# A change to a kernel

A Trainium2 kernel in raw Bass. Each change is traced through the code before it is run; then its result is given, and at the end why.

## The inputs

From the reference program:

~~~python
kernel_name = 'mk_xattn_ffn_d2_seqx_r4_2d2a1c'
~~~

The reference program's inputs, by name, type and shape:

~~~text
x: float32 [8, 256, 256]
ctx_1024: float32 [8, 256, 256]
L0_xattn_igate_w: float32 [8, 768]
L0_xattn_igate_b: float32 [8]
L0_xattn_fgate_w: float32 [8, 768]
L0_xattn_fgate_b: float32 [8]
L0_xattn_norm_w: float32 [256]
L0_ffn_Wg: float32 [256, 32]
L0_ffn_W1: float32 [32, 256, 128]
L0_ffn_W2: float32 [32, 128, 256]
L0_ffn_W3: float32 [32, 256, 128]
L0_ffn_Ws1: float32 [256, 256]
L0_ffn_Ws2: float32 [256, 256]
L0_ffn_Ws3: float32 [256, 256]
L1_xattn_pe: float32 [512, 64]
L1_xattn_W_in: float32 [256, 256]
L1_xattn_b_in: float32 [256]
L1_xattn_g_ln: float32 [256]
L1_xattn_beta_ln: float32 [256]
L1_xattn_Wp1: float32 [64, 320]
L1_xattn_bp1: float32 [320]
L1_xattn_Wp2: float32 [320, 256]
L1_xattn_bp2: float32 [256]
L1_xattn_a: float32 [1]
L1_xattn_g1: float32 [256]
L1_xattn_be1: float32 [256]
L1_xattn_W1a: float32 [256, 512]
L1_xattn_b1a: float32 [512]
L1_xattn_W1b: float32 [512, 256]
L1_xattn_b1b: float32 [256]
L1_xattn_g2: float32 [256]
L1_xattn_be2: float32 [256]
L1_xattn_W2a: float32 [256, 512]
L1_xattn_b2a: float32 [512]
L1_xattn_W2b: float32 [512, 256]
L1_xattn_b2b: float32 [256]
L1_ffn_w_router: float32 [256, 8]
L1_ffn_w_gating: float32 [256, 8]
L1_ffn_w_gate: float32 [8, 256, 1024]
L1_ffn_w_up: float32 [8, 256, 1024]
L1_ffn_w_down: float32 [8, 1024, 256]
~~~

## The kernel

This version passes the check below. Parts that the changes do not touch are left out, as marked.

~~~python
import concourse.bass as bass
from concourse import mybir
from contextlib import ExitStack
F32 = mybir.dt.float32
F32R = mybir.dt.float32r
BF16 = mybir.dt.bfloat16
U32 = mybir.dt.uint32
I32 = mybir.dt.int32
ALU = mybir.AluOpType
ACT = mybir.ActivationFunctionType
AXX = mybir.AxisListType.X
P = 128
B, SEQ, D = 8, 256, 256
NT = B * SEQ // P
# ... lines 15 to 17 left out
E1 = 8
FT = 96
BLK = 512
# ... lines 21 to 23 left out
U_FA, U_FB, U_L1 = 1, 3, 5
N_L1 = 32
TILES = B * SEQ * TOPK // P + E0
PAIRS = TILES // 2
EW = 3 * D
# ... lines 29 to 32 left out
PLAIN = 32
M_FA = 4
M_L1 = M_FA + 8
FIRST = 8
BLOCKS = (("A", 0), ("A", 1), ("B", 0), ("A", 2), ("B", 1), ("A", 3), ("B", 2), ("B", 3))
TURNS = (("A", 0), ("A", 1), ("B", 0), ("A", 2), ("B", 1), ("A", 3), ("L", 0), ("B", 2), ("B", 3), ("L", 1), ("L", 2), ("L", 3))
YG = 6
def build(nc, dram, out_d):
    ctx = ExitStack()
    with ctx:
        base = (nc.sbuf_base + 63) // 64 * 64
        ctx.enter_context(nc.sbuf_tensor("arena", [P, ARENA], mybir.dt.uint8))
        top = [base]
        start, end = {}, {}
        def at(name, shape, dt=F32, off=None):
            n = 2 if dt == BF16 else 4
            for s in shape[1:]:
                n *= s
            n = (n + 63) // 64 * 64
            if off is None:
                off = top[0]
                top[0] += n
            start[name], end[name] = off, off + n
            return nc.alloc_sbuf_tensor_at(name, shape, dt, offset=off)
# ... lines 57 to 59 left out
        xn = at("xn", [P, NT, D])
        xTH = at("xTH", [P, 2, NT * P], F32R)
        xTL = at("xTL", [P, 2, NT * P], F32R)
# ... lines 63 to 70 left out
        ident = at("ident", [P, P])
        bcv = at("bcv", [P, 7, D])
        cols = at("cols", [P, 19])
        sc0 = at("sc0", [P, NT, E0])
        sc1 = at("sc1", [P, NT, E0])
        sc2 = at("sc2", [P, NT, E0])
        sc3 = at("sc3", [P, NT, E0])
        selm = at("selm", [P, NT, E0], BF16)
        cw2 = at("cw2", [P, NT, 16])
        st = at("st", [P, NT, 6])
        mv = at("mv", [P, NT, 2])
# ... lines 82 to 85 left out
        sm = at("sm", [P, NT, 2])
        sm2 = at("sm2", [P, NT])
# ... lines 88 to 100 left out
        words = at("words", [1, PAIRS + 4], I32)
        ptab = at("ptab", [1, E0], I32)
        zcol = at("zcol", [P, 1])
        tri = at("tri", [P, 2, P], BF16)
        wg0 = at("wg0", [P, 2, E0])
# ... lines 106 to 113 stand in the diff
        gwt = at("gwt", [P, 6, 16])
        gbias = at("gbias", [P, 1])
# ... lines 116 to 125 left out
        eS = at("eS", [P, 3, EW])
# ... lines 127 to 150 left out
        fH = at("fH", [P, 2, 2, BLK], F32R, start["eS"])
        fL0 = at("fL0", [P, 2, BLK], F32R, end["xnL"])
        fL1 = at("fL1", [P, 2, BLK], F32R, start["sg"])
        bT = at("bT", [P, 2, D], F32R, start["bcv"])
        oT = at("oT", [P, P], F32R, start["tri"])
        bf = at("bf", [P, 2, D], F32R, start["sc1"])
        bh = at("bh", [P, 2, D], F32, start["sc3"])
        vA = at("vA", [P, 2, NT], F32, start["sc2"])
# ... lines 159 to 166 stand in the diff
        xl = at("xl", [P, 4, 2, D], F32, start["ya"])
        yo = at("yo", [P, 4, 2, D], F32, end["xl"])
# ... lines 169 to 171 left out
        rh = at("rh", [P, 2, 2, P], F32, end["rs_"])
        cmpt = at("cmpt", [1, TILES, E0], F32, start["dcw"])
        upf = at("upf", [1, PAIRS + 4], F32, end["cmpt"])
        downf = at("downf", [1, PAIRS + 4], F32, end["upf"])
        downw = at("downw", [1, PAIRS + 4], I32, end["downf"])
        lgT = at("lgT", [E0, NT * P], F32, start["vext"])
        yg = at("yg", [P, 4, TOPK, D], F32, start["vext"])
        assert end["yg"] <= end["vext"]
        zn = at("zn", [P, B, 2, D], F32, start["ya"])
        Zs = at("Zs", [P, 2, 4, 512], F32, start["wS"])
# ... lines 182 to 203 left out
        ps = ctx.enter_context(nc.psum_tensor("ps", [P, 8, 512], F32))
        def sem(name):
            return ctx.enter_context(nc.semaphore(name))
# ... lines 207 to 222 left out
        id2_done = sem("id2_done")
# ... lines 224 to 265 left out
        xT_copied = sem("xT_copied")
        xT_high = sem("xT_high")
        xT_low = sem("xT_low")
# ... lines 269 to 271 left out
        logits_done = sem("logits_done")
        shifted_done = sem("shifted_done")
        exp_done = sem("exp_done")
        chosen_done = sem("chosen_done")
        counts_done = sem("counts_done")
# ... lines 277 to 286 stand in the diff
        residual_added = sem("residual_added")
        xs_d = nc.dram_tensor("slots_in", (TILES * P, D), F32, kind="Internal").ap()
# ... lines 289 to 322 left out
        evac_done = sem("evac_done")
        block = ctx.enter_context(nc.Block())
# ... lines 325 to 334 left out
        def f32(ap):
            return ap.bitcast(F32)
# ... lines 337 to 343 left out
        def _(sp):
            xv = dram["x"].rearrange("b (h p) d -> p (b h) d", p=P)
            cv = dram["ctx"].rearrange("b (h p) d -> p (b h) d", p=P)
            sp.dma_start(ident[:, :], dram["ident"]).then_inc(const_loaded, 16)
            sp.dma_start(x[:, :, :], xv).then_inc(x_loaded, 16)
            sp.dma_start(cx[:, :, :], cv).then_inc(ctx_loaded, 16)
            for t, n in ((gwt, "gw"), (gbias, "gbias"), (maskT, "maskT"), (bcv, "bcv"), (cols, "cols"), (iot, "iot"), (tilen, "tilen"),
                         (tri, "tri"), (wg0, "wg0"), (wg1, "wg1"), (alog, "alog"), (nl, "nl")):
                sp.dma_start(t[tuple(slice(None) for _ in t.shape)], dram[n]).then_inc(const_loaded, 16)
# ... lines 353 to 388 left out
        def _(dve):
            steps = [0]
            def link(ins):
                steps[0] += 1
                ins.then_inc(dve_step, 1)
                dve.wait_ge(dve_step, steps[0])
# ... lines 395 to 564 left out
            def bc(ap, k):
                return ap.unsqueeze(2).to_broadcast([P, NT, k])
# ... lines 567 to 674 left out
            dve.wait_ge(evac_done, 4 * M_FA)
            def tile_low(q, b):
                dve.wait_ge(tT_high, q + 1)
                wait(dve, tU_done, q - 1)
                dve.tensor_tensor(hL[:, b, :], ps[:, b, :], f32(hH[:, b, :]), ALU.subtract).then_inc(tT_low, 1)
# ... lines 680 to 684 left out
            def hidden_low(q, b):
                dve.wait_ge(tH_high, q + 1)
                wait(dve, tile_done, pairs_done(q - 1))
                dve.tensor_tensor(rhL[:, b, :, :], ps[:, 4 + b, 0:D].rearrange("p (t c) -> p t c", t=2), f32(rhH[:, b, :, :]),
                                  ALU.subtract).then_inc(tH_low, 1)
# ... lines 690 to 715 left out
            def turn(kind, g):
                return TURNS.index((kind, g))
            def combine(n):
                dve.wait_ge(gathered[n % YG], 64 * (n // YG + 1))
                for k in range(TOPK):
                    last = dve.scalar_tensor_tensor(x[:, n, :], slot_rows(n)[:, k, :], wk[:, n, k:k + 1], x[:, n, :], ALU.mult, ALU.add)
# ... lines 722 to 728 stand in the diff
                statistics(ya if kind == "B" else x, g)
                for n in range(4 * g, 4 * g + 4):
# ... lines 731 to 754 stand in the diff
                dve.wait_ge(silu_done, n + 1)
                dve.tensor_tensor(hL[:, n % 2, :], hF[:, n % 2, :], f32(hH[:, n % 2, :]), ALU.subtract).then_inc(h_low, 1)
            def block_out(kind, g):
                pos = BLOCKS.index((kind, g))
# ... lines 759 to 761 left out
                for t in range(4):
                    n = 4 * g + t
                    acc = ps[:, 4 + 2 * (pos % 2) + t // 2, (t % 2) * D:(t % 2 + 1) * D]
                    if kind == "A":
                        dve.scalar_tensor_tensor(ya[:, n, :], x[:, n, :], scl[:, 0, n:n + 1], acc, ALU.mult, ALU.add).then_inc(evac_done, 1)
                    else:
                        dve.tensor_tensor(x[:, n, :], acc, x[:, n, :], ALU.add).then_inc(evac_done, 1)
                dve.wait_ge(evac_done, 4 * (M_FA + pos + 1))
            def gated(g):
                for n in range(4 * g, 4 * g + 4):
                    dve.scalar_tensor_tensor(ya[:, n, :], ya[:, n, :], ofs[:, 0, n:n + 1], dcw[:, n, :], ALU.add, ALU.mult).then_inc(block_added, 1)
                dve.wait_ge(block_added, 4 * g + 4)
            def weight_low(kind, i):
                raw, high, low, gain = {"A": (rawA[:, i, :, :], blocks(wH, 1 - i, True), blocks(wL, 1 - i, True), 0),
                                        "B": (blocks(wS, 1 - i, True), fH[:, i, :, :], (fL0, fL1)[i], 4)}[kind]
                dve.wait_ge(w_high, 1 + 2 * "AB".index(kind) + i + 1)
# ... lines 778 to 780 left out
                dve.tensor_tensor(low[:, 1, :], raw[:, 1, :], f32(high[:, 1, :]), ALU.subtract).then_inc(w_low, 1)
# ... lines 782 to 785 left out
            dve.tensor_tensor(oT[:, :], ident[:, 0:1].to_broadcast([P, P]), ident[:, 1:2].to_broadcast([P, P]), ALU.add).then_inc(bias_ready, 1)
# ... lines 787 to 793 left out
            dve.wait_ge(bias_moved, 1)
# ... lines 795 to 801 stand in the diff
            combine(5)
            ffn_low("A", 0, 0)
            combine(6)
# ... lines 805 to 817 stand in the diff
            combine(8)
            ffn_low("A", 1, 2)
            ffn_low("A", 1, 3)
            turned_low("B", 0)
            combine(9)
            block_out("A", 1)
            ffn_low("B", 0, 0)
# ... lines 825 to 838 stand in the diff
            combine(13)
            block_out("B", 0)
            ffn_low("A", 2, 2)
            ffn_low("A", 2, 3)
            turned_low("B", 1)
            combine(14)
# ... lines 845 to 911 stand in the diff
                dve.wait_ge(silu_done, n + 1)
                dve.tensor_tensor(hF[:, b, :], sg[:, b, :], ps[:, 2 + b, :], ALU.mult).then_inc(mul_done, 1)
                dve.wait_ge(mul_done, n + 1 - PLAIN)
                wait(dve, down_done, n - 1)
                dve.tensor_copy(hH[:, b, :], hF[:, b, :]).then_inc(h_high, 1)
            def expert_low(it, local):
                n, b = it * 16 + (8 * U_L1 + local), local % 2
                dve.wait_ge(h_high, n + 1 - PLAIN)
                dve.tensor_tensor(hL[:, b, :], hF[:, b, :], f32(hH[:, b, :]), ALU.subtract).then_inc(h_low, 1)
            def mixed(it, pair, half):
                m = it * 8 + (M_L1 + pair)
                dve.wait_ge(down_done, it * 16 + (8 * U_L1 + 2 * pair + 2))
                wait(dve, evac_done, m * 4 - 12)
                for t in (2 * half, 2 * half + 1):
                    tile = pair % 4 * 4 + t
                    acc = ps[:, 4 + 2 * (pair % 2) + t // 2, (t % 2) * D:(t % 2) * D + D]
                    dve.scalar_tensor_tensor(x[:, tile, :], acc, cw2[:, tile, bass.ds(it, 1)], x[:, tile, :],
                                             ALU.mult, ALU.add).then_inc(evac_done, 1)
            def body(it, first=False):
                for local in range(16):
                    expert_step(it, local)
                    if local >= 3:
                        mixed(it, (local - 3) // 2, (local - 3) % 2)
# ... lines 935 to 940 stand in the diff
            for part in range(13, 16):
                mixed(N_L1 // 2 - 1, part // 2, part % 2)
        @block.scalar
        def _(act):
# ... lines 945 to 953 left out
            def mix_copy(j, dst):
                act.wait_ge(mixT_done, j + 1)
                act.activation(dst, ps[:, j % 4, :], ACT.Identity).then_inc(mixT_copied, 1)
# ... lines 957 to 963 left out
            act.activation(rg[:, :], ps[:, 4, 0:256], ACT.Identity, bias=gbias[:, :]).then_inc(gates_copied, 1)
            act.wait_ge(negabs_done, 1)
            act.activation(r2[64:, :], r1[64:, :], ACT.Exp).then_inc(softplus_done, 1)
# ... lines 967 to 973 left out
            act.activation(eE[:, :, :], rT[:, :, 64:128], ACT.Exp).then_inc(rowsT_copied, 1)
# ... lines 975 to 979 left out
            for i in range(B * NH):
# ... lines 981 to 983 left out
                act.activation(Dm[:, i % 2, 256:384], ps[:, 2 + i % 2, 256:384], ACT.Exp, bias=aT[:, 1, i:i + 1]).then_inc(decay_done, 1)
# ... lines 985 to 990 left out
            act.activation(rstd[:, :, :, :], rstd[:, :, :, :], ACT.Exp, scale=-0.5).then_inc(head_rstd, 1)
            act.activation(ea[:, :], alog[:, :], ACT.Exp).then_inc(window_done, 1)
            act.wait_ge(window_done, 1)
            act.activation(wnd[:, :], nl[:, :], ACT.Exp, scale=ea[:, :]).then_inc(window_done, 1)
# ... lines 995 to 1018 left out
            def copy_logits(q, width):
                for g in range(4):
                    act.wait_ge(logitsT_done, 4 * q + g + 1)
                    act.activation(lgT[0:width, g * 512:(g + 1) * 512], ps[0:width, 4 + g, :], ACT.Copy).then_inc(logitsT_copied, 1)
            def split_high(u, slot, loaded, plain=False):
                act.wait_ge(stage_loaded[slot], loaded)
                wait(act, down_done, (u - 1) * 8)
                act.activation(blocks(wH, slot, plain), blocks(wS, slot, plain), ACT.Copy).then_inc(w_high, 1)
            def silu(n, b, muls):
                wait(act, mul_done, n - 1 - muls)
                act.wait_ge(up_done, n + 1)
                act.activation(sg[:, b, :], ps[:, b, :], ACT.Silu).then_inc(silu_done, 1)
# ... lines 1031 to 1084 left out
            act.wait_ge(evac_done, 4 * M_FA)
# ... lines 1086 to 1110 left out
            def normalise(kind, g):
                src, dst = {"A": (x, xnA), "B": (ya, xnB), "L": (x, xnL)}[kind]
                j = 1 + "ABL".index(kind)
                act.wait_ge(scaled[kind], g + 1)
                if g:
                    act.wait_ge(xT_done, 8 + 2 * TURNS.index((kind, g - 1)) + 2)
                for t in range(4):
# ... lines 1118 to 1128 stand in the diff
                act.wait_ge(up_done, n + 1)
                wait_low(act, n - 1)
                act.activation(hF[:, n % 2, :], ps[:, n % 2, :], ACT.Silu, bias=cb[:, col:col + 1])
                act.wait_ge(down_done, n - 1)
                act.activation(hH[:, n % 2, :], ps[:, n % 2, :], ACT.Silu, bias=cb[:, col:col + 1]).then_inc(silu_done, 1)
            def weight_high(kind, i):
                raw, high, gain = {"A": (rawA[:, i, :, :], blocks(wH, 1 - i, True), 0),
                                   "B": (blocks(wS, 1 - i, True), fH[:, i, :, :], 4)}[kind]
# ... lines 1137 to 1185 left out
            turned("B", 2)
            ffn_silu("B", 2, 0)
            ffn_silu("B", 2, 1)
            normalise("B", 3)
# ... lines 1190 to 1220 stand in the diff
            def link(ins):
                steps[0] += 1
                ins.then_inc(pool_step, 1)
                pool.wait_ge(pool_step, steps[0])
# ... lines 1225 to 1234 left out
            pool.tensor_tensor(id2[:, :], ident[:, 0:64], ident[:, 64:128], ALU.add).then_inc(id2_done, 1)
            pool.wait_ge(id2_done, 1)
# ... lines 1237 to 1249 left out
            for b in range(B):
# ... lines 1251 to 1253 left out
                pool.tensor_tensor(hc, hN[:, b % 2, :].rearrange("p (g d) -> p g d", d=DH), rows_of(mean[:, b % 2, :, :]),
                                   ALU.subtract).then_inc(head_centred, 1)
# ... lines 1256 to 1263 left out
            def low_parts(r, groups=range(4)):
                for j in range(2 * groups[0], 2 * groups[-1] + 2):
                    g, c = j // 2, j % 2
                    pool.wait_ge(xT_high, 8 * r + j + 1)
                    pool.tensor_tensor(xTL[:, c, g * 512:(g + 1) * 512], tF[:, j % 2, :],
                                       f32(xTH[:, c, g * 512:(g + 1) * 512]), ALU.subtract).then_inc(xT_low, 1)
            def add_bias(r, which, g):
                pool.wait_ge(norm_done, NT * (r + 1) + 4 * g + 4)
                t = ya[:, 4 * g:4 * g + 4, :]
                pool.tensor_tensor(t, t, bcv[:, which:which + 1, :].to_broadcast([P, 4, D]), ALU.add).then_inc(bias_added, 1)
            def split_low(u, slot, plain=False):
                pool.wait_ge(w_high, u + 1)
                pool.tensor_tensor(blocks(wL, slot, plain), blocks(wS, slot, plain), f32(blocks(wH, slot, plain)),
                                   ALU.subtract).then_inc(w_low, 1)
            def low(n, b):
                pool.wait_ge(h_high, n + 1)
                pool.tensor_tensor(hL[:, b, :], hF[:, b, :], f32(hH[:, b, :]), ALU.subtract).then_inc(h_low, 1)
            def split_expert(e):
# ... lines 1282 to 1285 left out
                pool.tensor_tensor(high, eS[:, e % 3, :], zcol[:, :].to_broadcast([P, EW]), ALU.add).then_inc(ew_high, 1)
                pool.wait_ge(ew_high, e + 1)
                pool.tensor_tensor(low_, eS[:, e % 3, :], f32(high), ALU.subtract).then_inc(ew_ready, 1)
            low_parts(0)
            pool.wait_ge(w_high, 1)
            pool.tensor_tensor(sL[:, :], sS[:, :], f32(sH[:, :]), ALU.subtract).then_inc(w_low, 1)
# ... lines 1292 to 1303 left out
            pool.wait_ge(evac_done, 4 * M_FA)
# ... lines 1305 to 1312 left out
            def gather(n):
                wait(pool, combined, n - YG + 1)
                for k in range(TOPK):
# ... lines 1316 to 1359 stand in the diff
                if not last:
                    split_low(it * 2 + (U_L1 + 2), 1)
            with pool.Fori(0, N_L1 // 2 - 1) as it:
                experts(it, False)
# ... lines 1364 to 1369 stand in the diff
                src, g, c = (cx, xn)[j // 8], j % 8 // 2, j % 2
                wait(pe, mixT_copied, j - 3)
                if src is xn:
                    pe.wait_ge(norm_done, 4 * g + 4)
                for t in range(4):
                    last = pe.transpose(ps[:, j % 4, t * P:(t + 1) * P], src[:, 4 * g + t, c * P:(c + 1) * P], ident[:, :])
# ... lines 1376 to 1378 left out
            for b in range(B):
                for k in range(4):
# ... lines 1381 to 1390 stand in the diff
            def scores(i):
# ... lines 1392 to 1402 left out
                pe.matmul(ps[:, 2 + i % 2, 256:384], sel[:, i, :], MHL[:, P:SEQ], start=False, stop=True,
                          skip_group_check=True).then_inc(arg_done, 1)
# ... lines 1405 to 1422 left out
            for k in range(3):
# ... lines 1424 to 1429 stand in the diff
                first = 256 * (lt % 2) + lt // 2
                for k in range(3):
                    rows = P if k < 2 else 64
# ... lines 1433 to 1438 stand in the diff
                    for k in range(2):
# ... lines 1440 to 1445 stand in the diff
                    for k in range(2):
                        last = pe.matmul(ps[:, b, r * D:(r + 1) * D], kT[:, k, b * SEQ + r:(b + 1) * SEQ:2], Win[:, k, :],
# ... lines 1448 to 1453 stand in the diff
                    if j >= 4:
                        pe.wait_ge(xT_copied, 8 * r + j - 3)
                    pe.wait_ge(norm_done, NT * (r + 1) + 4 * g + 4)
                    for t in range(4):
                        last = pe.transpose(ps[:, j % 4, t * P:(t + 1) * P], xn[:, 4 * g + t, c * P:(c + 1) * P], ident[:, :])
                    last.then_inc(xT_done, 1)
            def logits(r, q, gH, gL, width):
                pe.wait_ge(gate_split, 1)
                for g in range(4):
                    pe.wait_ge(xT_low, 8 * r + 2 * g + 2)
                    i = 0
                    for k in range(2):
                        for a, w in ((xTH, gH), (xTL, gH), (xTH, gL)):
                            last = pe.matmul(ps[0:width, 4 + g, :], w[:, k, :], a[:, k, g * 512:(g + 1) * 512],
                                             start=i == 0, stop=i == 5)
                            i += 1
                    last.then_inc(logitsT_done, 1)
                pe.wait_ge(logitsT_copied, 4 * (q + 1))
                for n in range(NT):
                    last = pe.transpose(ps[:, 4, n * width:(n + 1) * width], lgT[0:width, n * P:(n + 1) * P],
                                        ident[0:width, 0:width])
                last.then_inc(logits_done, 1)
# ... lines 1476 to 1493 left out
            def down(n, local, m, slot, pair, opens, closes):
                c, b = local % 2, local % 2
                wait_low(pe, n + 1)
                if opens:
                    wait(pe, evac_done, (m - 1) * 4)
                for t in range(4):
                    o = ps[:, 4 + 2 * pair + t // 2, (t % 2) * D:(t % 2 + 1) * D]
                    col = 2 * BLK + c * D
                    for q, (h, w, s) in enumerate(((hH, wH, sH), (hL, wH, sH), (hH, wL, sL))):
                        last = pe.matmul(o, h[:, b, t * P:(t + 1) * P], piece(w, s, slot, col, D),
                                         start=(opens and t % 2 == 0 and q == 0), stop=(closes and q == 2), skip_group_check=True)
                last.then_inc(down_done, 1)
            transposes(0)
            logits(0, 0, wg0H, wg0L, E0)
            pe.wait_ge(chosen_done, 1)
# ... lines 1509 to 1514 stand in the diff
                    up(i, i, 0, None, 0)
# ... lines 1516 to 1543 left out
            pe.wait_ge(evac_done, 4 * M_FA)
# ... lines 1545 to 1600 left out
            for it in range(PAIRS // 4):
                v = ahead
                for j in range(4):
# ... lines 1604 to 1610 left out
                    hidden_transpose(q, j % 2)
# ... lines 1612 to 1625 stand in the diff
                if c == 0:
                    pe.wait_ge(xT_low, 8 + 2 * TURNS.index((kind, g)) + 2)
# ... lines 1628 to 1640 left out
            def ffn_down(kind, g, c):
# ... lines 1642 to 1644 left out
                if c == 0:
                    pe.wait_ge(evac_done, 4 * (M_FA + pos - 1))
# ... lines 1647 to 1652 left out
                for t in range(4):
# ... lines 1654 to 1656 left out
                    for q, (h, w) in enumerate(((hH, high), (hL, high), (hH, low))):
                        last = pe.matmul(o, h[:, n % 2, t * P:(t + 1) * P], w, start=False, stop=(c == 3 and q == 2),
                                         skip_group_check=True)
# ... lines 1660 to 1670 left out
            def block(kind, g, following, between=None):
                ffn_up(kind, g, 0)
                ffn_up(kind, g, 1)
                if between:
                    turn(*between)
                ffn_up(kind, g, 2)
                ffn_down(kind, g, 0)
                ffn_up(kind, g, 3)
                ffn_down(kind, g, 1)
                if following:
                    turn(*following)
                ffn_down(kind, g, 2)
                ffn_down(kind, g, 3)
            pe.wait_ge(first_loaded, 32)
            column_bias("A", [rawA[:, 0, :, :], rawA[:, 1, :, :]], 2)
# ... lines 1686 to 1707 stand in the diff
                down(it * 16 + (8 * U_L1 + local), local, it * 8 + (M_L1 + local // 2), 1 - local // 8, local // 2 % 2,
                     local % 2 == 0, local % 2 == 1)
            def experts(it, last):
                for local in range(16):
                    if local < 14:
                        expert_up(it, local + 2)
                    elif not last:
                        expert_up(it + 1, local - 14)
# ... lines 1716 to 1723 stand in the diff
    n = 4 * FT
# ... lines 1725 to 1739 left out
    tri = np.stack([(t < s) * 1.0, np.ones((P, P))], 1)
    nl = -np.stack([2 * p, 2 * (p + P), 2 * p + 1, 2 * (p + P) + 1], 1)
    f = np.float32
    return {"ident": np.eye(P).astype(f), "fz": forward(p).astype(f), "fw": fw.astype(f), "gi": gfull.astype(f),
            "maskT": mask, "tri": tri, "nl": nl.astype(f), "iot": np.tile(np.arange(E0), (P, 1)).astype(f),
# ... lines 1745 to 1756 left out
    A = constants(np)
# ... lines 1758 to 1789 left out
    A = {k: np.ascontiguousarray(v) for k, v in A.items()}
# ... lines 1791 to 1795 left out
~~~

## The check

Each version is built for the chip and then run in the instruction-level simulator with its race detector on. The run must end, and the outputs must be finite and agree with the reference within bounds. A version can fail by a data race, a semaphore race, a deadlock, NaN or inf, wrong values, a read of memory that it has not written, or a refusal by the build. The simulator fills memory that was never written with NaN and refuses most reads of bytes that still belong to an earlier tile. The race detector takes semaphore waits and drains, with what follows from them, as order. Queue order serves between TensorE's matmuls and transposes, except in the row-tile case below; on another engine it does not order a compute instruction's write after an earlier compute instruction's read, whatever the distance. It also counts as data races, when nothing orders them, two engines on one PSUM bank and 32-partition quadrant, reads included; two matmuls from different row tiles of one tiling mode into one bank and quadrant; and two Pool instructions in which different Q7 cores both read or both write the same 16 partitions, the cores being counted from each operand's start partition. A wait on an engine's compute instruction covers its earlier compute instructions. Most reads of SBUF or PSUM bytes last written under another tensor's name are refused, padding included.

## Change 1, to the kernel above

~~~diff
--- before.py
+++ after.py
@@ -106,8 +106,8 @@
         wg0H = at("wg0H", [P, 2, E0], F32R)
         wg0L = at("wg0L", [P, 2, E0], F32R)
         wg1 = at("wg1", [P, 2, 16])
-        wg1H = at("wg1H", [P, 2, 16], F32R)
-        wg1L = at("wg1L", [P, 2, 16], F32R)
+        wg1HL = at("wg1HL", [P, 2, 2, 16], F32R)
+        wg1H, wg1L = wg1HL[:, 0, :, :], wg1HL[:, 1, :, :]
         vext = at("vext", [P, NT, NH, DH + 1])
         maskT = at("maskT", [P, 384], BF16)
         idb = at("idb", [P, P], BF16)
@@ -159,8 +159,8 @@
         scl = at("scl", [P, 4, NT], F32, end["vA"])
         ofs = at("ofs", [P, 4, NT], F32, end["scl"])
         cb = at("cb", [P, 8], F32, end["ofs"])
-        half = at("half", [P, 2, 4], F32, end["cb"])
-        assert end["fH"] <= end["eS"] and end["fL0"] <= end["xn"] and end["half"] <= end["sc2"] and end["oT"] <= end["tri"]
+        u8 = at("u8", [P, 2, 4], F32, end["cb"])
+        assert end["fH"] <= end["eS"] and end["fL0"] <= end["xn"] and end["u8"] <= end["sc2"] and end["oT"] <= end["tri"]
         eHL = at("eHL", [P, RING, 2, EW], F32R, start["wS"])
         assert end["eHL"] <= end["wL"]
         eFlat = eHL[:, :, :, :].rearrange("p r a c -> p (r a c)")
@@ -277,10 +277,8 @@
         cw_done = sem("cw_done")
         bias_ready = sem("bias_ready")
         bias_moved = sem("bias_moved")
-        half_set = sem("half_set")
         columns_ready = sem("columns_ready")
-        spread = {k: sem("spread" + k) for k in "ABL"}
-        rooted = {k: sem("rooted" + k) for k in "ABL"}
+        logits_read = sem("logits_read")
         scaled = {k: sem("scaled" + k) for k in "ABL"}
         normed = {k: sem("normed" + k) for k in "ABL"}
         block_added = sem("block_added")
@@ -722,7 +720,7 @@
                     if k < TOPK - 1:
                         link(last)
                 last.then_inc(combined, 1)
-            def spreads(kind, g):
+            def scales(kind, g):
                 r = slice(4 * g, 4 * g + 4)
                 if kind == "A":
                     dve.wait_ge(combined, 4 * g + 4)
@@ -731,24 +729,25 @@
                     last = dve.bn_aggr(mv[:, n, :], st[:, n, :])
                 link(last)
                 last = dve.tensor_scalar(vA[:, 0, r], mv[:, r, 1], EPS, None, ALU.add)
+                j = 1 + "ABL".index(kind)
+                v, y, u, o = vA[:, 0, r], scl[:, j, r], u8[:, 0, :], ofs[:, j, r]
+                m = mv[:, r, 0]
                 if kind == "A":
                     last = dve.tensor_scalar(vA[:, 1, r], mv[:, r, 1], 1.0 + EPS, EPS * EPS, ALU.mult, ALU.add)
-                last.then_inc(spread[kind], 1)
-                dve.wait_ge(spread[kind], g + 1)
-            def scales(kind, g):
-                r = slice(4 * g, 4 * g + 4)
-                dve.wait_ge(rooted[kind], g + 1)
-                if kind == "A":
-                    dve.scalar_tensor_tensor(ofs[:, 0:2, r], mv[:, r, 0].unsqueeze(1).to_broadcast([P, 2, 4]), -1.0, scl[:, 0:2, r],
-                                             ALU.mult, ALU.mult).then_inc(scaled[kind], 1)
-                else:
-                    j = 1 + "ABL".index(kind)
-                    dve.scalar_tensor_tensor(ofs[:, j, r], mv[:, r, 0], -1.0, scl[:, j, r], ALU.mult, ALU.mult).then_inc(scaled[kind], 1)
+                    v, y, u, o = vA[:, 0:2, r], scl[:, 0:2, r], u8[:, :, :], ofs[:, 0:2, r]
+                    m = m.unsqueeze(1).to_broadcast([P, 2, 4])
+                link(last)
+                link(dve.tensor_scalar(y.bitcast(I32), v.bitcast(I32), -0.5, 1597463007.0, ALU.mult, ALU.add))
+                for _ in range(3):
+                    link(dve.tensor_tensor(u, y, y, ALU.mult))
+                    link(dve.scalar_tensor_tensor(u, u, -0.5, v, ALU.mult, ALU.mult))
+                    link(dve.scalar_tensor_tensor(y, u, 1.5, y, ALU.add, ALU.mult))
+                dve.scalar_tensor_tensor(o, m, -1.0, y, ALU.mult, ALU.mult).then_inc(scaled[kind], 1)
                 dve.wait_ge(scaled[kind], g + 1)
-            def turned_low(kind, g):
+            def turned_low(kind, g, bank=2):
                 for c in range(2):
                     dve.wait_ge(xT_copied, 8 + 2 * turn(kind, g) + c + 1)
-                    dve.tensor_tensor(xTL[:, c, g * 512:(g + 1) * 512], ps[:, 2 + c, :], f32(xTH[:, c, g * 512:(g + 1) * 512]),
+                    dve.tensor_tensor(xTL[:, c, g * 512:(g + 1) * 512], ps[:, bank + c, :], f32(xTH[:, c, g * 512:(g + 1) * 512]),
                                       ALU.subtract).then_inc(xT_low, 1)
             def ffn_low(kind, g, c):
                 n = FIRST + 4 * BLOCKS.index((kind, g)) + c
@@ -795,7 +794,6 @@
             dve.tensor_tensor(cb[:, :], ps[:, 1, 0:8], cols[:, 8:16], ALU.add).then_inc(columns_ready, 1)
             combine(2)
             combine(3)
-            spreads("A", 0)
             scales("A", 0)
             combine(4)
             turned_low("A", 0)
@@ -805,13 +803,11 @@
             ffn_low("A", 0, 1)
             combine(7)
             ffn_low("A", 0, 2)
-            spreads("A", 1)
+            scales("A", 1)
             ffn_low("A", 0, 3)
-            scales("A", 1)
             block_out("A", 0)
             turned_low("A", 1)
             gated(0)
-            spreads("B", 0)
             ffn_low("A", 1, 0)
             scales("B", 0)
             ffn_low("A", 1, 1)
@@ -825,14 +821,12 @@
             combine(10)
             ffn_low("B", 0, 1)
             combine(11)
-            spreads("A", 2)
             ffn_low("B", 0, 2)
             scales("A", 2)
             ffn_low("B", 0, 3)
             gated(1)
-            spreads("B", 1)
+            scales("B", 1)
             turned_low("A", 2)
-            scales("B", 1)
             ffn_low("A", 2, 0)
             combine(12)
             ffn_low("A", 2, 1)
@@ -845,67 +839,70 @@
             block_out("A", 2)
             ffn_low("B", 1, 0)
             combine(15)
-            spreads("A", 3)
             ffn_low("B", 1, 1)
             scales("A", 3)
+            ffn_low("B", 1, 2)
             gated(2)
-            ffn_low("B", 1, 2)
-            spreads("B", 2)
             ffn_low("B", 1, 3)
             scales("B", 2)
             turned_low("A", 3)
-            spreads("L", 0)
+            scales("L", 0)
             block_out("B", 1)
             ffn_low("A", 3, 0)
-            scales("L", 0)
             ffn_low("A", 3, 1)
-            spreads("L", 1)
             turned_low("L", 0)
             ffn_low("A", 3, 2)
             ffn_low("A", 3, 3)
             turned_low("B", 2)
+            scales("L", 1)
             block_out("A", 3)
             ffn_low("B", 2, 0)
             gated(3)
-            spreads("B", 3)
             ffn_low("B", 2, 1)
             scales("B", 3)
             ffn_low("B", 2, 2)
-            scales("L", 1)
             ffn_low("B", 2, 3)
             turned_low("B", 3)
             block_out("B", 2)
             ffn_low("B", 3, 0)
-            spreads("L", 2)
+            scales("L", 2)
             ffn_low("B", 3, 1)
             turned_low("L", 1)
-            scales("L", 2)
             ffn_low("B", 3, 2)
             ffn_low("B", 3, 3)
             turned_low("L", 2)
             block_out("B", 3)
-            spreads("L", 3)
             scales("L", 3)
-            turned_low("L", 3)
-            l1 = ps[:, 4, 0:NT * 16].rearrange("p (n a e) -> p n a e", n=NT, a=2)
-            s1 = sc0[:, :, 0:16].rearrange("p n (a e) -> p n a e", a=2)
-            smb = sm[:, :, :].unsqueeze(3).to_broadcast([P, NT, 2, E1])
-            dve.wait_ge(logits_done, 2)
-            link(dve.tensor_reduce(sm[:, :, :], l1, AXX, ALU.max))
-            link(dve.tensor_tensor(s1, l1, smb, ALU.subtract))
-            dve.tensor_scalar(s1[:, :, 1, :], s1[:, :, 1, :], 10.0, None, ALU.mult).then_inc(shifted_done, 1)
-            dve.wait_ge(exp_done, 2)
-            link(dve.tensor_reduce(sm[:, :, :], s1, AXX, ALU.add))
-            link(dve.reciprocal(sm[:, :, :], sm[:, :, :]))
-            link(dve.tensor_tensor(s1, s1, smb, ALU.mult))
-            link(dve.tensor_tensor(sc1[:, :, 0:8], s1[:, :, 0, :], s1[:, :, 1, :], ALU.mult))
-            link(dve.tensor_reduce(sm2[:, :], sc1[:, :, 0:8], AXX, ALU.add))
-            link(dve.tensor_scalar(sm2[:, :], sm2[:, :], 1e-9, None, ALU.add))
-            link(dve.reciprocal(sm2[:, :], sm2[:, :]))
-            for a in range(2):
-                last = dve.tensor_tensor(cw2[:, :, a:16:2], sc1[:, :, 0:8], bc(sm2[:, :], E1), ALU.mult)
-            last.then_inc(cw_done, 1)
-            dve.wait_ge(cw_done, 1)
+            def router_shift(bank, first, count, order):
+                r = slice(first, first + count)
+                both = ps[:, bank, 0:count * 32].rearrange("p (n h f) -> p n h f", n=count, h=2)
+                s1 = sc0[:, r, 0:16]
+                s1v = s1.rearrange("p n (a e) -> p n a e", a=2)
+                dve.wait_ge(logits_done, 1 + order)
+                link(dve.tensor_copy(s1, both[:, :, 0, :]))
+                dve.tensor_tensor(s1, s1, both[:, :, 1, :], ALU.add).then_inc(logits_read, 1)
+                dve.wait_ge(logits_read, order)
+                link(dve.tensor_reduce(sm[:, r, :], s1v, AXX, ALU.max))
+                link(dve.tensor_tensor(s1v, s1v, sm[:, r, :].unsqueeze(3).to_broadcast([P, count, 2, E1]), ALU.subtract))
+                dve.tensor_scalar(s1v[:, :, 1, :], s1v[:, :, 1, :], 10.0, None, ALU.mult).then_inc(shifted_done, 1)
+            def router_weights(first, count, order):
+                r = slice(first, first + count)
+                s1v = sc0[:, r, 0:16].rearrange("p n (a e) -> p n a e", a=2)
+                s2 = sc1[:, r, 0:8]
+                dve.wait_ge(exp_done, 1 + order)
+                link(dve.tensor_reduce(sm[:, r, :], s1v, AXX, ALU.add))
+                link(dve.reciprocal(sm[:, r, :], sm[:, r, :]))
+                link(dve.tensor_tensor(s1v, s1v, sm[:, r, :].unsqueeze(3).to_broadcast([P, count, 2, E1]), ALU.mult))
+                link(dve.tensor_tensor(s2, s1v[:, :, 0, :], s1v[:, :, 1, :], ALU.mult))
+                link(dve.tensor_reduce(sm2[:, r], s2, AXX, ALU.add))
+                link(dve.tensor_scalar(sm2[:, r], sm2[:, r], 1e-9, None, ALU.add))
+                link(dve.reciprocal(sm2[:, r], sm2[:, r]))
+                for a in range(2):
+                    last = dve.tensor_tensor(cw2[:, r, a:16:2], s2, sm2[:, r].unsqueeze(2).to_broadcast([P, count, E1]), ALU.mult)
+                last.then_inc(cw_done, 1)
+                dve.wait_ge(cw_done, order)
+            router_shift(5, 0, 12, 1)
+            router_weights(0, 12, 1)
             def expert_step(it, local):
                 n, b = it * 16 + (8 * U_L1 + local), local % 2
                 wait_low(dve, n - 1)
@@ -935,6 +932,12 @@
                     elif not first:
                         mixed(it - 1, (local + 13) // 2, (local + 13) % 2)
                     expert_low(it, local)
+                    if first and local == 0:
+                        turned_low("L", 3, bank=6)
+                    if first and local == 1:
+                        router_shift(6, 12, 4, 2)
+                    if first and local == 2:
+                        router_weights(12, 4, 2)
             body(0, first=True)
             with dve.Fori(1, N_L1 // 2) as it:
                 body(it)
@@ -1118,11 +1121,11 @@
                     n = 4 * g + t
                     act.activation(dst[:, t, :], src[:, n, :], ACT.Identity, scale=scl[:, j, n:n + 1],
                                    bias=ofs[:, j, n:n + 1]).then_inc(normed[kind], 1)
-            def turned(kind, g):
+            def turned(kind, g, bank=2):
                 i = TURNS.index((kind, g))
                 for c in range(2):
                     act.wait_ge(xT_done, 8 + 2 * i + c + 1)
-                    act.activation(xTH[:, c, g * 512:(g + 1) * 512], ps[:, 2 + c, :], ACT.Identity).then_inc(xT_copied, 1)
+                    act.activation(xTH[:, c, g * 512:(g + 1) * 512], ps[:, bank + c, :], ACT.Identity).then_inc(xT_copied, 1)
             def ffn_silu(kind, g, c):
                 n = FIRST + 4 * BLOCKS.index((kind, g)) + c
                 col = (0 if kind == "A" else 4) + c
@@ -1190,31 +1193,38 @@
             ffn_silu("B", 2, 2)
             ffn_silu("B", 2, 3)
             turned("B", 3)
+            split_high(U_L1, 1, 16 * (U_L1 // 2))
             normalise("L", 1)
             ffn_silu("B", 3, 0)
             ffn_silu("B", 3, 1)
             turned("L", 1)
             normalise("L", 2)
-            split_high(U_L1, 1, 16 * (U_L1 // 2))
             ffn_silu("B", 3, 2)
             ffn_silu("B", 3, 3)
             turned("L", 2)
             normalise("L", 3)
-            turned("L", 3)
-            copy_logits(1, 16)
-            act.wait_ge(shifted_done, 2)
-            s1 = sc0[:, :, 0:16]
-            act.activation(s1, s1, ACT.Exp).then_inc(exp_done, 1)
-            def experts(it, last):
+            def exponentials(first, count, order):
+                s1 = sc0[:, first:first + count, 0:16]
+                act.wait_ge(shifted_done, 1 + order)
+                act.activation(s1, s1, ACT.Exp).then_inc(exp_done, 1)
+            def expert_silu(it, local, last):
+                silu(it * 16 + (8 * U_L1 + local), local % 2, PLAIN)
+                if local == 2:
+                    split_high(it * 2 + (U_L1 + 1), 0, it * 16 + 16 * (U_L1 // 2 + 1))
+                if local == 10 and not last:
+                    split_high(it * 2 + (U_L1 + 2), 1, it * 16 + 16 * (U_L1 // 2 + 1))
+            exponentials(0, 12, 1)
+            for local in range(16):
+                expert_silu(0, local, False)
+                if local == 1:
+                    turned("L", 3, bank=6)
+                if local == 3:
+                    exponentials(12, 4, 2)
+            with act.Fori(1, N_L1 // 2 - 1) as it:
                 for local in range(16):
-                    silu(it * 16 + (8 * U_L1 + local), local % 2, PLAIN)
-                    if local == 2:
-                        split_high(it * 2 + (U_L1 + 1), 0, it * 16 + 16 * (U_L1 // 2 + 1))
-                    if local == 10 and not last:
-                        split_high(it * 2 + (U_L1 + 2), 1, it * 16 + 16 * (U_L1 // 2 + 1))
-            with act.Fori(0, N_L1 // 2 - 1) as it:
-                experts(it, False)
-            experts(N_L1 // 2 - 1, True)
+                    expert_silu(it, local, False)
+            for local in range(16):
+                expert_silu(N_L1 // 2 - 1, local, True)
         @block.gpsimd
         def _(pool):
             steps = [0]
@@ -1316,44 +1326,16 @@
                     pool.indirect_dma_start(slot_rows(n)[:, k, :], None, ys_d, bass.IndirectOffsetOnAxis(ap=idG[:, n, k:k + 1], axis=0),
                                             bounds_check=TILES * P - 1, oob_is_err=False).then_inc(gathered[n % YG], 16)
             def add_residual(g):
-                pool.wait_ge(block_added, 4 * g + 4)
+                pool.wait_ge(scaled["B"], g + 1)
                 t = x[:, 4 * g:4 * g + 4, :]
                 pool.tensor_tensor(t, t, ya[:, 4 * g:4 * g + 4, :], ALU.add).then_inc(residual_added, 1)
-            def root(kind, g):
-                r = slice(4 * g, 4 * g + 4)
-                pool.wait_ge(spread[kind], g + 1)
-                if kind == "A":
-                    pool.tensor_tensor(scl[:, 0:2, r], vA[:, 0:2, r], half[:, :, :], ALU.pow).then_inc(rooted[kind], 1)
-                else:
-                    pool.tensor_tensor(scl[:, 1 + "ABL".index(kind), r], vA[:, 0, r], half[:, 0, :], ALU.pow).then_inc(rooted[kind], 1)
-            pool.memset(half[:, :, :], -0.5).then_inc(half_set, 1)
-            for n in range(6):
+            for n in range(12):
                 gather(n)
-            pool.wait_ge(half_set, 1)
-            root("A", 0)
-            for n in range(6, 10):
+            add_residual(0)
+            for n in range(12, 16):
                 gather(n)
-            root("A", 1)
-            gather(10)
-            gather(11)
-            root("B", 0)
-            add_residual(0)
-            gather(12)
-            gather(13)
-            root("A", 2)
-            gather(14)
-            gather(15)
-            root("B", 1)
-            add_residual(1)
-            root("A", 3)
-            root("B", 2)
-            add_residual(2)
-            root("L", 0)
-            root("L", 1)
-            root("B", 3)
-            add_residual(3)
-            root("L", 2)
-            root("L", 3)
+            for g in range(1, 4):
+                add_residual(g)
             split_low(U_L1, 1)
             def experts(it, last):
                 split_low(it * 2 + (U_L1 + 1), 0)
@@ -1364,6 +1346,9 @@
             experts(N_L1 // 2 - 1, True)
         @block.tensor
         def _(pe):
+            def spare(bank, count):
+                for _ in range(count):
+                    pe.matmul(ps[:, bank, 0:384], idb[:, :], maskT[:, :], start=True, stop=True)
             pe.wait_ge(const_loaded, 13 * 16)
             pe.wait_ge(ctx_loaded, 16)
             for j in range(16):
@@ -1381,10 +1366,13 @@
                     rhs = (qT, kT)[k // 2][:, k % 2, b * SEQ:(b + 1) * SEQ]
                     last = pe.matmul(ps[:, 4, 0:SEQ], gateW[:, k, b, :], rhs, start=(b == 0 and k == 0), stop=(b == B - 1 and k == 3))
             last.then_inc(gates_done, 1)
+            pe.wait_ge(id2_done, 1)
+            spare(6, 42)
             pe.wait_ge(rows_done, 1)
             for h in range(2):
                 last = pe.transpose(ps[:, 5, h * P:(h + 1) * P], AE[:, h * P:(h + 1) * P], ident[:, :])
             last.then_inc(rowsT_done, 1)
+            spare(6, 10)
             pe.wait_ge(sel_done, 1)
             pe.wait_ge(vext_done, 1)
             pe.wait_ge(rowsT_copied, 1)
@@ -1424,6 +1412,7 @@
                 rows = P if k < 2 else 64
                 last = pe.matmul(ps[0:rows, k, :], Wp1[:, k * P:k * P + rows], peT[:, :], start=True, stop=True)
             last.then_inc(pos1_done, 1)
+            spare(3, 36)
             pe.wait_ge(pos1_silu, 1)
             pe.wait_ge(head_read, B)
             for lt in range(4):
@@ -1433,6 +1422,7 @@
                     last = pe.matmul(ps[:, 4 + lt // 2, (lt % 2) * D:(lt % 2 + 1) * D], h1T[0:rows, k, first:first + 255:2],
                                      Wp2[0:rows, k, :], start=k == 0, stop=k == 2)
             last.then_inc(pos2_done, 1)
+            spare(3, 30)
             pe.wait_ge(filt_done, 1)
             for e in range(2):
                 for f in range(4):
@@ -1440,6 +1430,7 @@
                         last = pe.matmul(ps[0:FT, 2 * e + f // 2, (f % 2) * D:(f % 2 + 1) * D], FW[:, 2 * e + k, f, :],
                                          wf[:, 2 * e + k, :], start=k == 0, stop=k == 1)
             last.then_inc(filtF_done, 1)
+            spare(4, 8)
             pe.wait_ge(filtF_copied, 1)
             for b in range(B):
                 for r in range(2):
@@ -1448,6 +1439,7 @@
                                          start=k == 0, stop=k == 1)
                 last.then_inc(zlin_done, 1)
             pe.wait_ge(zlin_copied, B)
+            spare(5, 220)
             def transposes(r):
                 for j in range(8):
                     g, c = j // 2, j % 2
@@ -1509,6 +1501,7 @@
             rhs = selm[:, :, :].rearrange("p n e -> p (n e)")
             pe.matmul(ps[:, 6, :], tri[:, 0, :], rhs, start=True, stop=True)
             pe.matmul(ps[:, 5, :], tri[:, 1, :], rhs, start=True, stop=True).then_inc(counts_done, 1)
+            spare(7, 80)
             pe.wait_ge(xT_copied, 8)
             for i in range(9):
                 if i < 8:
@@ -1612,14 +1605,15 @@
                     if q:
                         tile_down(q - 1, (j + 1) % 2, v[j])
             tile_down(PAIRS - 1, 1, wrap)
-            def turn(kind, g):
+            def turn(kind, g, idle=0, bank=2):
                 i = TURNS.index((kind, g))
                 src = {"A": xnA, "B": xnB, "L": xnL}[kind]
+                pe.wait_ge(xT_low, 8 + 2 * i)
+                spare(bank, idle)
                 pe.wait_ge(normed[kind], 4 * g + 4)
                 for c in range(2):
-                    pe.wait_ge(xT_low, 8 + 2 * (i - 1) + c + 1 if i else 8)
                     for t in range(4):
-                        last = pe.transpose(ps[:, 2 + c, t * P:(t + 1) * P], src[:, t, c * P:(c + 1) * P], ident[:, :])
+                        last = pe.transpose(ps[:, bank + c, t * P:(t + 1) * P], src[:, t, c * P:(c + 1) * P], ident[:, :])
                     last.then_inc(xT_done, 1)
             def ffn_up(kind, g, c):
                 n = FIRST + 4 * BLOCKS.index((kind, g)) + c
@@ -1686,22 +1680,28 @@
             for i in range(2):
                 pe.wait_ge(stage_loaded[1 - i], 16 + 16 * i)
             column_bias("B", [blocks(wS, 1, True), blocks(wS, 0, True)], 6).then_inc(bias_moved, 1)
-            turn("A", 0)
+            turn("A", 0, 130)
             pe.wait_ge(columns_ready, 1)
             block("A", 0, None)
-            turn("A", 1)
+            turn("A", 1, 16)
             block("A", 1, ("B", 0))
-            block("B", 0, ("A", 2))
+            block("B", 0, ("A", 2, 16))
             block("A", 2, ("B", 1))
             block("B", 1, ("A", 3))
             block("A", 3, ("B", 2), ("L", 0))
             block("B", 2, ("B", 3))
-            block("B", 3, None, ("L", 1))
-            turn("L", 2)
-            turn("L", 3)
-            pe.wait_ge(evac_done, 4 * M_L1)
-            pe.wait_ge(xT_low, 32)
-            logits(3, 1, wg1H, wg1L, 16)
+            block("B", 3, ("L", 2), ("L", 1))
+            def router_logits(bank, first, count):
+                for n in range(first, first + count):
+                    o = ps[:, bank, (n - first) * 32:(n - first) * 32 + 32]
+                    for k in range(2):
+                        pe.matmul(o, xTH[:, k, n * P:(n + 1) * P], wg1HL[:, :, k, :], start=k == 0, stop=False, skip_group_check=True)
+                        last = pe.matmul(o[:, 0:16], xTL[:, k, n * P:(n + 1) * P], wg1H[:, k, :], start=False, stop=k == 1,
+                                         skip_group_check=True)
+                last.then_inc(logits_done, 1)
+            pe.wait_ge(evac_done, 4 * (M_L1 - 1))
+            pe.wait_ge(xT_low, 8 + 2 * len(TURNS) - 2)
+            router_logits(5, 0, 12)
             def expert_up(it, local):
                 up(it * 16 + (8 * U_L1 + local), local, it * 2 + (U_L1 + local // 8), 1 - local // 8, PLAIN)
             def expert_down(it, local):
@@ -1716,8 +1716,25 @@
                     expert_down(it, local)
             expert_up(0, 0)
             expert_up(0, 1)
-            pe.wait_ge(cw_done, 1)
-            with pe.Fori(0, N_L1 // 2 - 1) as it:
+            pe.wait_ge(evac_done, 4 * M_L1)
+            turn("L", 3, bank=6)
+            expert_up(0, 2)
+            pe.wait_ge(logits_read, 1)
+            expert_down(0, 0)
+            expert_up(0, 3)
+            pe.wait_ge(xT_low, 8 + 2 * len(TURNS))
+            router_logits(6, 12, 4)
+            expert_down(0, 1)
+            expert_up(0, 4)
+            pe.wait_ge(logits_read, 2)
+            expert_down(0, 2)
+            for local in range(3, 16):
+                if local < 14:
+                    expert_up(0, local + 2)
+                else:
+                    expert_up(1, local - 14)
+                expert_down(0, local)
+            with pe.Fori(1, N_L1 // 2 - 1) as it:
                 experts(it, False)
             experts(N_L1 // 2 - 1, True)
 def constants(np):
~~~

### Trace

1. Hunks in order.
- `wg1H`/`wg1L` become views of `wg1HL`. `half` becomes `u8`. Semaphores `half_set`, `spread`, `rooted` go and `logits_read` comes.
- DVE: `spreads`+`scales` merge, with an integer-guess Newton root. `turned_low` gets `bank`. The schedule moves, and the router splits into 12 + 4 tiles.
- ACT: `turned` gets `bank`, `split_high(U_L1, 1, ...)` moves up, `exponentials` is split, iteration 0 is peeled.
- Pool: `root` goes, and `add_residual` waits on `scaled["B"]`.
- PE: `spare` matmuls go into banks 6, 6, 3, 3, 4, 5, 7, 2. `turn` waits earlier, `router_logits` uses bank 5 then bank 6, iteration 0 is peeled.

2. Space. `wg1HL` is 256 B, the same as the two 128 B tensors. `u8` is 32 B padded to 64, exactly as `half`, and the assert is carried over.

3. Newton root. Link 1 covers both `vA` rows. The guess is -0.5·bits + 1597463007. For v = 1 the bits are 1.065e9 and the result is about 1.065e9, inside int32. Fp32 rounding costs at most some tens of units, harmless to a guess. Then u = y², u = -0.5·u·v, y = (u + 1.5)·y, three times: a correct rsqrt step. Every step is linked, so the in-place reads see finished data. For A, `y`, `u`, `v`, `m` are all [P,2,4]; for B and L, [P,4]. `u8` is written before it is read, and its reuse follows a linked read.

4. Does `scales` read data too early? B,g always follows `gated(g)`, which ends in a wait on `block_added`. L0 follows `block_out("B", 0)`, L1 follows B1, L2 follows B2, L3 follows B3. A1 waits `combined` >= 8 and stands after `combine(7)`.

5. Pool order. `gather(11)` needs `combined` >= 6. `add_residual(0)` needs `scaled["B"]` >= 1, and DVE reaches `scales("B", 0)` having needed only gathers up to 7. `combine(12)` needs `gather(12)`, issued after that. `gather(15)` needs `combined` >= 10, met by `combine(9)`. `add_residual(1)` needs `scaled["B"]` >= 2, before `block_out("B", 1)`. No cycle. The Pool write of `x` comes after ACT's normalise read, through `normed`, PE and `block_out("A")`.

6. Moved `split_high(5, 1, 32)`. Its `wait(act, down_done, 32)` is 8 + 24 downs, so blocks at positions 0 to 5, every A block, are through with `wH`. B blocks read `fH`. The SP load behind `stage_loaded[1]` is left out.

7. Spares.
- Bank 6 while gates use 4 and rows use 5: no printed reader.
- Bank 3 after pos1 (banks 0 to 2): the score readers precede by dataflow, in lines partly left out.
- Bank 4 after `filt_done`; bank 5 after `zlin_copied` >= B.
- Bank 7 after `logitsT_copied` >= 4.
- Bank 2 in `turn("A", 0, 130)` precedes the `normed` wait. The bias read is `ps[:, 1, 0:8]`, bank 1, and tile work shows `ps[:, b]` and `ps[:, 4 + b]`. The last reader of bank 2 in the tile phase is left out, but a final `tile_down` must follow the hidden values.
- `turn("A", 1, 16)` waits `xT_low` >= 10, so banks 2 and 3 are read.
- Who writes `idb`? That line is left out. The `id2_done` wait covers whatever Pool issued up to it.

8. Router maths. `wg1HL[:, :, k, :]` is [P,2,16], so 32 output columns: high·H in 0:16, high·L in 16:32. `xTL`·H adds into 0:16. `start` at k = 0 clears bits over the bank, but the earlier tile's group is finished and its data stay. The Trainium skill (PSUM) says only bits are cleared, not data. Tile 11 ends at column 384, within 512. DVE copies one half and adds the other, one PSUM input each.

9. First router part. `evac_done` >= 44 means block position 6 (B2, banks 4 and 5) is evacuated; B3 is position 7 in banks 6 and 7. `xT_low` >= 30 covers L2: 8 + 2·10 + 2. DVE waits `logits_done` >= 2: one from `logits(0, ...)`, one here. `shifted_done` and `exp_done` reach 2, `cw_done` 1. ACT reaches `exponentials(0, 12, 1)` after `normalise("L", 3)`, whose `scaled["L"]` is given before `router_shift`.

10. Block B3. PE does up 0, up 1, turn L1, up 2, down 0, up 3, down 1, turn L2. L2 waits `xT_low` >= 28, from `turned_low("L", 1)` after `ffn_low("B", 3, 1)`, and `normed["L"]` >= 12, from ACT after `turned("L", 1)`. Neither needs down 2, so there is no cycle.

11. Peeled iteration, n = 40 on.
- Ups 40 and 41 use banks 0 to 3. `xT_low` 30 frees 2 and 3; the h_low chain of B3 frees 0 and 1.
- `evac_done` >= 48, then turn L3 in banks 6 and 7.
- Up 42 needs the product of 40, which DVE does before `turned_low("L", 3, bank=6)`.
- Down 40 writes banks 4 and 5 after `logits_read` >= 1.
- DVE `turned_low` needs ACT `turned` after silu 41, which needs only up 41.
- Up 43 needs the product of 41, step local 1. Then `xT_low` >= 32 and router logits in bank 6, whose readers are done.
- DVE `router_shift(6, 12, 4, 2)` follows `expert_low(0, 1)` and waits `logits_done` 3. PE needs only product 41 for that.
- Down 41, then up 44, which needs product 42. That step waits for down 40, done.
- `logits_read` >= 2, then down 42 into banks 6 and 7.
- ACT `exponentials(12, 4, 2)` comes after silu 43, whose up precedes the router matmuls. DVE `router_weights` waits `exp_done` 3 after `expert_low(0, 2)`. It closes.

12. Data use. Among the expert ups, group 3 columns first serve local 6, and `expert_up(0, 6)` is issued at local 4, after `xT_low` 32. `cw2` tiles 12 to 15 are first read at `mixed(0, 3, 0)`, local 9; they are written at local 2. Tiles 0 to 11 are ready before `body(0)`.

13. Aliases. `fL1` lies on `sg`. ACT writes `sg` for n = 40 after `up_done` 41, and the TensorE page says matmuls complete in program order, so B3's reads are over. `sc1` overlays `bf`, but `s2` is written before it is read.

14. Loop ranges. PE and ACT run 0 peeled, 1 to 14, then 15. DVE runs 0, then 1 to 15. At local 14 and 15 the peeled PE code issues `expert_up(1, 0)` and `(1, 1)`, as the loop body does. Counts agree.

15. Weighing. The riskiest access is the router's bank 5 next to `expert_down(0, 0)`, closed by `pe.wait_ge(logits_read, 1)`; the bank 6 twin is closed by `logits_read` 2. What remains is unseen: the writer of `idb`, later overlays of `maskT`, and whether the builder takes a [P,2,16] moving operand against a flat output. No printed line shows a fault, so a pass is expected.

Verdict before the run: it passes the check (chance of passing: 79 in 100).

### Result

The version passed the check.

## Why change 1 passed

A near version read memory that it had not written, or went out of bounds:

~~~text
RuntimeError: Attempt to read data for sbuf tensor wg1HL_165 (id: 123) accessed memory that's potentially conflicting with
  - wg1H_101 (line 56, 
~~~

From that version to this one:

~~~diff
--- before.py
+++ after.py
@@ -107,6 +107,6 @@
         wg0L = at("wg0L", [P, 2, E0], F32R)
         wg1 = at("wg1", [P, 2, 16])
-        wg1H = at("wg1H", [P, 2, 16], F32R)
-        wg1L = at("wg1L", [P, 2, 16], F32R)
+        wg1HL = at("wg1HL", [P, 2, 2, 16], F32R)
+        wg1H, wg1L = wg1HL[:, 0, :, :], wg1HL[:, 1, :, :]
         vext = at("vext", [P, NT, NH, DH + 1])
         maskT = at("maskT", [P, 384], BF16)
@@ -175,6 +175,4 @@
         downf = at("downf", [1, PAIRS + 4], F32, end["upf"])
         downw = at("downw", [1, PAIRS + 4], I32, end["downf"])
-        wg1HL = at("wg1HL", [P, 2, 2, 16], F32R, start["wg1H"])
-        assert start["wg1L"] == end["wg1H"] and end["wg1HL"] == end["wg1L"]
         lgT = at("lgT", [E0, NT * P], F32, start["vext"])
         yg = at("yg", [P, 4, TOPK, D], F32, start["vext"])
~~~

The narrowest point is the new router operand `wg1HL[:, :, k, :]`. One matmul reads the high and low gate weights together, 2 × 16 = 32 columns, while the code elsewhere knows them as `wg1H` and `wg1L`. The line that keeps this right is `wg1H, wg1L = wg1HL[:, 0, :, :], wg1HL[:, 1, :, :]`. Whatever writes either half (those lines are left out) then writes the tensor that the matmul reads.

The near version allocated two separate 128 B tensors and laid `wg1HL` over them at `start["wg1H"]`. Its assert proved that the addresses met, and each byte sat where the view puts it. The simulator still refused: the read of `wg1HL_165` met bytes that belonged to `wg1H_101`. The deciding rule is the check's own: most reads of bytes last written under another tensor's name are refused, and this matmul's read was one. Only the naming differs, so that failure concerns the checker; no run on a chip is shown.

Bank reuse also holds in the printed order. `pe.wait_ge(logits_read, 1)` stands before `expert_down(0, 0)` writes banks 4 and 5. `pe.wait_ge(logits_read, 2)` stands before `expert_down(0, 2)` writes banks 6 and 7.

The trace in hindsight. The forecast was right. Steps 8 to 12 decided it, with the router's maths, waits and bank reuse. The gap lies in step 2, which counts the 256 B of `wg1HL` but never asks under which name those bytes are written before the router reads them; that is the very point the near version broke. Steps 6 and 7 rested on left-out lines for the load of stage slot 1, the earlier readers of the spare banks and the writer of `idb`. Step 7 also inferred the last reader of bank 2. The pass settles `idb` and the `maskT` overlays in the simulator only, and that the builder takes the [P,2,16] moving operand against a flat output.

To carry over. When two tensors are to be read as one operand, check that the joint tensor is the allocation and the old names are slices of it; an assert on matching offsets does not satisfy a checker that tracks the writing tensor's name.
